# A change to a kernel

A Trainium2 kernel in raw Bass. Each change is traced through the code before it is run; then its result is given, and at the end why.

## The inputs

The reference program's inputs, by name, type and shape:

~~~text
x: float32 [2, 128, 256]
ctx_1024: float32 [2, 2048, 128]
mask_BxS2_bf1: bool [2, 2048]
L0_xattn_Wq: float32 [256, 2048]
L0_xattn_Wk: float32 [128, 1024]
L0_xattn_Wv: float32 [128, 1024]
L0_xattn_Wo: float32 [2048, 256]
L0_attn_w_qkv: float32 [256, 768]
L0_attn_w_out: float32 [256, 256]
L0_attn_q_gain: float32 [16]
L0_ffn_router_weight: float32 [8, 256]
L0_ffn_router_bias: float32 [8]
L0_ffn_gate_up_proj: float32 [8, 256, 512]
L0_ffn_gate_up_proj_bias: float32 [8, 512]
L0_ffn_down_proj: float32 [8, 256, 256]
L0_ffn_down_proj_bias: float32 [8, 256]
~~~

## The kernel

This version passes the check below. Parts that the changes do not touch are left out, as marked.

~~~python
import concourse.bass as bass
from concourse import mybir
from contextlib import ExitStack
import math
def perceiver_block(nc, x, ctx, ctxT, mask, Wq, WkT, WvT, Wo, w_qkv, w_out, q_gain, router_wT_, router_b,
                    gate_up, gate_up_biasT, down, down_bias, rope, out):
    f32, i32, f32r, bf16, u8 = mybir.dt.float32, mybir.dt.int32, mybir.dt.float32r, mybir.dt.bfloat16, mybir.dt.uint8
    f16 = mybir.dt.float16
    ALU, ACT, AX = mybir.AluOpType, mybir.ActivationFunctionType, mybir.AxisListType
    P = 128
    B, T, D = x.shape
    DV, KEYS = ctxT.shape[0], ctxT.shape[2]
    DC = D // P
    H = Wo.shape[1]
    G = WkT.shape[1]
    KB = KEYS // P
    PAIRS = B * G
    SH = 16
    SD = D // SH
    E, TWO_I = gate_up.shape[0], gate_up.shape[2]
    IC = TWO_I // 2 // P
    SCALE = 1.0 / math.sqrt(P)
    MASKED = 2.0 ** 100
    CAUSAL = -3.0e38
    LN_EPS, UNIT_EPS = 1e-5, 1e-6
    SHIFT, TOP, TINY = 10.0, 14, 2.0 ** -100
    EXP_BITS, ONE_EXP = 0x7F800000, float(1 << 23)
    ROOT_BITS = float(0x5F3759DF)
    ALPHA, LIMIT = 1.702, 7.0
    es = ExitStack()
    with es:
        at = {"next": (nc.sbuf_base + 63) // 64 * 64}
        def size(dt):
            return {f32: 4, f32r: 4, bf16: 2, f16: 2, u8: 1}[dt]
# ... lines 35 to 47 left out
        def region(nbytes):
            start = at["next"]
            at["next"] += nbytes
            return lambda skip=0: {"next": start + skip, "end": start + nbytes}
        def sem(name):
            return es.enter_context(nc.semaphore(name))
# ... lines 54 to 100 left out
        QUARTER = KEYS // 2
# ... lines 102 to 130 left out
        EA, DA = 3, 2
# ... lines 132 to 147 left out
        def per_row(name, shape, dt, piece, skip):
            out_ = []
            for b in range(B):
                o = r_ctx((2 * piece + b) * part + skip)
                out_.append(sb(f"{name}{b}", [P] + shape, dt, o))
                assert o["next"] <= r_ctx()["next"] + (2 * piece + b + 1) * part, name
            return out_
# ... lines 155 to 157 left out
        sq = per_row("sq", [2 * D], f32, 1, 0)
        res = per_row("res", [D], f32, 1, 0)
        hT1 = per_row("hT1", [DC * P], f32, 1, 2048)
# ... lines 161 to 167 left out
        yT = per_row("yT", [DC * P], f32, 1, 7168)
# ... lines 169 to 173 left out
        hT2 = per_row("hT2", [DC, T], f32, 3, 6144)
# ... lines 175 to 182 left out
        rank = per_row("rank", [E], f32, 1, 1120)
# ... lines 184 to 186 left out
        ps = es.enter_context(nc.psum_tensor("ps", [P, 8 * 512], f32))
        def bank(k, n=512):
            return ps[:, 512 * k:512 * k + n]
# ... lines 190 to 207 left out
        u_ready, u_hi_ready, u_lo_ready, proj_ready, proj_added = sem("u_ready"), sem("u_hi_ready"), sem("u_lo_ready"), sem("proj_ready"), sem("proj_added")
# ... lines 209 to 212 left out
        AHEAD = 5
        def task_in(at):
            k = at - 1 + AHEAD
            return k if at >= 1 and k < len(prep) else None
        def task_bank(k):
            return 2 + (k - 1) % 4
        def engines_of(task):
            kind, n = task
            return {"hT": ("hT",), "q": ("act",), "qp": ("dve",)}[kind]
        def ctxT_part(j):
            keys = slice(j % 4 * 512, (j % 4 + 1) * 512)
            return tuple(w[:, j // 4, keys] for w in (ctxT_s, ctxT_hi, ctxT_lo))
        def ctx_part(j):
            blocks = slice(j % 4 * 4, j % 4 * 4 + 4)
            raw = ctx_s[:, j // 4 * KB + j % 4 * 4:j // 4 * KB + j % 4 * 4 + 4, :]
            return raw, ctx16_hi[j // 4][:, blocks, :], ctx16_lo[j // 4][:, blocks, :]
        def evacuated(task):
            e = engines_of(task)[-1]
            if e == "hT":
                return hT_copied, 2
            upto = prep[:prep.index(task) + 1]
            return (prep_act if e == "act" else prep_dve), sum(e in engines_of(t) for t in upto)
        n_act = sum("act" in engines_of(t) for t in prep)
        n_dve = sum("dve" in engines_of(t) for t in prep)
        HT_BANKS = (0, 6)
        WPRIME_AT = (14, 16, 18, 20, 22, 26, 30, 34)
        def each_pair(body):
            for m in range(PAIRS + 3):
                body(m)
        def wait_above(eng, s, value):
            if value > 0:
                eng.wait_ge(s, value)
        ROUND_AT, SPLIT_AT = [(), (36, 38, 40, 42)], [(), (37, 39, 41, 43)]
        ABS_AT = [(), (44, 46, 48, 50)]
        UP_AT, SPREAD_AT = (1, 51), (3, 55)
        SCALE_AT, LOW_AT = [(5, 7, 9, 11), (56, 58, 60, 62)], [(6, 8, 10, 12), (57, 59, 61, 63)]
        POWER_BANK, SCALED_BANK = (7, 5), (6, 4)
        def ctx_step(at, table):
            for b in range(B):
                if at in table[b]:
                    return 4 * b + table[b].index(at)
            return None
        def live(p):
            return 0 <= p < PAIRS
        def norm_count(n, b):
            return b if n == 0 else B + 2 * b + n - 1
        def norm_stats(dve, n, b, src):
            k = norm_count(n, b)
            dve.bn_stats(ln_st[:, n, b, :], src).then_inc(ln_stat, 1)
            dve.wait_ge(ln_stat, k + 1)
            dve.bn_aggr(ln_mv[:, n, b, :], ln_st[:, n, b, :]).then_inc(ln_aggr, 1)
            dve.wait_ge(ln_aggr, k + 1)
            dve.tensor_scalar(ln_ve[:, n, b:b + 1], ln_mv[:, n, b, 1:2], LN_EPS, None, ALU.add).then_inc(ln_var, 1)
        def norm_root(pool, n, b):
            k = norm_count(n, b)
            pool.wait_ge(ln_var, k + 1)
            pool.tensor_tensor(ln_rs[:, n, b:b + 1], ln_ve[:, n, b:b + 1], minus_half[:, 0:1], ALU.pow).then_inc(ln_rstd, 1)
        def norm_apply(dve, n, b, src, dst):
            k = norm_count(n, b)
            dve.wait_ge(ln_rstd, k + 1)
            dve.tensor_scalar(dst, src, ln_mv[:, n, b, 0:1], ln_rs[:, n, b:b + 1], ALU.subtract, ALU.mult).then_inc(ln_out, 1)
        s_ = {name: sem(name) for name in (
            "qk_copied", "rotated", "even_ready", "root_y", "norm_gain", "qkz_clear", "qk_final", "qk_pe",
            "squares", "v_pe", "v_ready", "self_nb", "self_exp", "self_pT", "self_y", "pT_copied",
            "yT_ready", "gap", "gap_exp", "gu_pe", "up_clip", "gate_min", "glu", "tanh_ready", "res_added",
            "root_u", "att_sum", "x1_ready", "norm_a", "norm_sums", "self_scores", "self_max", "att_inv",
            "x1_half", "self_inv", "self_sum", "inv_spread", "inv_turned", "inv_copied",
# ... lines 280 to 283 left out
        A_BANK, B_BANK = 2, 3
        S_BANK = [(2, 3, 2, 3), (2, 3, 4, 5)]
        T_BANK = [(2, 2, 2, 2), (2, 4, 5, 2)]
        R_BANK = 4
        S_SETS = [{0: (0, 1), 2: (2, 3)}, {0: (0, 1, 2, 3)}]
        Y_SETS = {1: (0, 1), 3: (2, 3)}
        def before_in(bank_, *lists):
            return [max([g + 1 for g, k in enumerate(banks) if k == bank_], default=0) for banks in lists]
        def run_steps(eng, step, steps):
            for name, n in steps:
                step(eng, name, n)
# ... lines 295 to 306 left out
        EXPERTS_0 = [
            (("gu", 0), "pe", 51), (("raw", 0), "act", 54), (("clip", 0), "dve", 55), (("tanh", 0), "act", 56),
            (("gu", 1), "pe", 53), (("glu", 0), "dve", 57), (("raw", 1), "act", 57), (("clip", 1), "dve", 59),
            (("bias", 0), "pe", 61), (("att_inv", 1), "dve", 61), (("x1", 1), "dve", 63), (("x1b", 1), "dve", 63),
            (("down", 0), "pe", 64)]
        def beside(eng, m, i):
            return [(name, 0) if isinstance(name, str) else name
                    for name, e, slot in SELF_0 + EXPERTS_0 if e == eng and m == G + 2 + slot // 8 and i == slot % 8] \
                if isinstance(m, int) else []
        LAST, HALF_BANK = B * E - 1, 4
        def expert_of(n):
            return min(n, LAST)
        def inner_of(n):
            return [n - LAST] if n >= LAST else list(range(IC))
        def inner_cols(n):
            return slice(inner_of(n)[0] * T, (inner_of(n)[-1] + 1) * T)
        def gu_bank(n):
            return bank(HALF_BANK if n > LAST else n % 2)
        def run_tail(eng, step, names):
            run_steps(eng, step, [(name, 1) if isinstance(name, str) else name for name in names])
        def rotate(eng, name, b):
            if name == "rope":
# ... lines 329 to 331 left out
                HD = SD // 2
# ... lines 333 to 353 left out
        def pool_step(pool, name, b):
            if name == "x1":
                pool.wait_ge(u_ready, G * (b + 1))
                pool.memset(vz[b][:, :, :], 0.0)
                pool.memset(qkz[b][:, :, :], 0.0).then_inc(s_("qkz_clear"), 1)
            elif name == "root1":
                norm_root(pool, 1, b)
            elif name == "proj":
                norm_root(pool, 2, b)
            elif name in ("unit", "rope"):
                rotate(pool, name, b)
        def act_step(act, name, b):
            def copy_out(wait_for, dst, src, done):
                act.wait_ge(s_(wait_for), b + 1)
                act.activation(dst, src, ACT.Copy).then_inc(s_(done), 1)
            if name == "hT1":
                copy_out("hT1_pe", hT1[b][:, :], bank(A_BANK, DC * P), "hT1_ready")
            elif name == "sq":
                act.wait_ge(s_("qk_pe"), b + 1)
                act.activation(sq[b][:, :], bank(B_BANK), ACT.Square).then_inc(s_("squares"), 1)
            elif name == "qk":
                act.wait_ge(s_("qk_pe"), b + 1)
                act.activation(qk_c[b][:, :], bank(B_BANK), ACT.Copy).then_inc(s_("qk_copied"), 1)
            elif name == "v":
# ... lines 378 to 383 left out
                last.then_inc(s_("v_ready"), 1)
            elif name == "qkTa":
                copy_out("qkTa_pe", qkT[b][:, 0:4, :], bank(A_BANK), "qkTa_ready")
            elif name == "qkTb":
                copy_out("qkTb_pe", qkT[b][:, 4:6, :], bank(B_BANK, 2 * P), "qkTb_ready")
            elif name[0] == "S":
                g = int(name[1])
                act.wait_ge(s_("self_nb"), 4 * b + g + 1)
                for n in range(4 * g, 4 * g + 4):
# ... lines 393 to 398 left out
            elif name[0] == "T":
                g = int(name[1])
                act.wait_ge(s_("self_pT"), 4 * b + g + 1)
                if g >= 2:
                    act.wait_ge(s_("self_y"), 4 * b + g - 1)
                act.activation(p1T[b][:, g % 2, :, :], bank(T_BANK[b][g]), ACT.Copy).then_inc(s_("pT_copied"), 1)
            elif name == "R":
                act.wait_ge(s_("inv_turned"), b + 1)
                act.activation(rT[b][:, :], bank(R_BANK, D), ACT.Copy).then_inc(s_("inv_copied"), 1)
            elif name == "hT2":
                copy_out("hT2_pe", hT2[b][:, :, :], bank(A_BANK, DC * P), "hT2_ready")
            elif name == "rank":
                act.wait_ge(s_("gap"), b + 1)
                act.activation(gap[b][:, 1:2], gap[b][:, 0:1], ACT.Exp).then_inc(s_("gap_exp"), 1)
            elif name == "raw":
                n = expert_of(b)
                k, e = n % 2, n % E
                act.wait_ge(s_("gu_pe"), b + 1)
                if n >= 2:
                    act.wait_ge(s_("up_clip"), n - 1)
                if n == 0:
                    act.wait_ge(p16_lo_ready, 4 * PAIRS)
                for j, dst, done in ((0, gate_r, "gate_raw"), (1, up_r, "up_raw")):
                    for ic in inner_of(b):
                        last = act.activation(dst[:, k, ic * T:(ic + 1) * T], gu_bank(b)[:, (j * IC + ic) * T:(j * IC + ic + 1) * T],
                                              ACT.Identity, bias=gu_biasT[:, ic, j, e:e + 1])
                    last.then_inc(s_(done), 1)
            elif name == "tanh":
                n = expert_of(b)
                act.wait_ge(s_("gate_min"), b + 1)
                if n >= 2:
                    act.wait_ge(s_("glu"), n - 1)
                act.activation(tanh_s[:, n % 2, inner_cols(b)], gate_s[:, n % 2, inner_cols(b)], ACT.Tanh, scale=ALPHA / 2)\
                    .then_inc(s_("tanh_ready"), 1)
            elif name == "store":
                store(act, 0)
        def store(act, b=B - 1):
            act.wait_ge(s_("res_added"), E * (b + 1))
            act.dma_start(out[b], res[b][:, :]).then_inc(out_stored, 16)
            if b == B - 1:
                act.wait_ge(out_stored, 16 * B)
        def newton(dve, b, k):
            y, s, u = norm_s[b][:, 2, :], norm_s[b][:, 1, :], norm_s[b][:, 0, :]
            dve.wait_ge(s_("root_y"), 4 * b + k + 1)
            dve.scalar_tensor_tensor(out=u, in0=y, scalar=-0.5, in1=y, op0=ALU.mult, op1=ALU.mult).then_inc(s_("root_u"), 1)
            dve.wait_ge(s_("root_u"), 6 * b + 2 * k + 1)
            dve.tensor_tensor(u, u, s, ALU.mult).then_inc(s_("root_u"), 1)
            dve.wait_ge(s_("root_u"), 6 * b + 2 * k + 2)
            dve.scalar_tensor_tensor(out=y, in0=u, scalar=1.5, in1=y, op0=ALU.add, op1=ALU.mult).then_inc(s_("root_y"), 1)
        def dve_step(dve, name, b):
            if name == "att_inv":
                dve.wait_ge(inv_ready, PAIRS)
                dve.wait_ge(attend_ready, b + 1)
                dve.tensor_scalar(att_inv[:, :], head_inv[:, (PAIRS - 1) % 2, :], attend[:, b:b + 1], None, ALU.mult)\
                    .then_inc(s_("att_inv"), 1)
            elif name == "x1":
                dve.wait_ge(proj_added, G if b == 0 else PAIRS - 1)
                dve.wait_ge(u_ready, G * (b + 1))
                dve.tensor_tensor(y1[b][:, :], att_acc[:, b, 0, :], att_acc[:, b, 1, :], ALU.add).then_inc(s_("att_sum"), 1)
            elif name == "x1b":
# ... lines 459 to 462 left out
            elif name == "stats1":
                dve.wait_ge(s_("x1_ready"), b + 1)
                if b == B - 1:
                    dve.wait_ge(proj_added, PAIRS)
                norm_stats(dve, 1, b, x1[b][:, :])
            elif name == "h1":
                norm_apply(dve, 1, b, x1[b][:, :], h1[b][:, :])
            elif name == "qk":
                dve.wait_ge(s_("squares"), b + 1)
                dve.tensor_reduce(norm_s[b][:, 0, :], sq[b][:, :].rearrange("p (h d) -> p h d", d=SD), AX.X, ALU.add).then_inc(s_("norm_a"), 1)
                dve.wait_ge(s_("norm_a"), b + 1)
                dve.tensor_scalar(norm_s[b][:, 1, :], norm_s[b][:, 0, :], UNIT_EPS, None, ALU.add).then_inc(s_("norm_sums"), 1)
# ... lines 475 to 477 left out
            elif name in ("inv0", "inv1", "inv2"):
                newton(dve, b, int(name[3]))
            elif name in ("unit", "rope"):
                rotate(dve, name, b)
            elif name[0] == "S":
                g = int(name[1])
                dve.wait_ge(consts_ready, 2)
                dve.wait_ge(s_("self_scores"), 4 * b + g + 1)
# ... lines 486 to 493 left out
            elif name[0] == "Z":
                g = int(name[1])
                dve.wait_ge(s_("self_exp"), 4 * b + g + 1)
                dve.tensor_reduce(stat_s[b][:, 2, 4 * g:4 * g + 4], sm1[b][:, 4 * g:4 * g + 4, :], AX.X, ALU.add).then_inc(s_("self_sum"), 1)
            elif name == "R":
# ... lines 499 to 508 left out
                last.then_inc(s_("inv_spread"), 1)
            elif name == "yT":
                dve.wait_ge(s_("inv_copied"), b + 1)
                dve.wait_ge(s_("self_y"), 4 * b + 4)
                dve.tensor_tensor(yT[b][:, :], bank(B_BANK, DC * P), rT[b][:, :], ALU.mult).then_inc(s_("yT_ready"), 1)
            elif name == "proj":
                dve.wait_ge(s_("self_proj"), b + 1)
                dve.tensor_tensor(x2[b][:, :], x1[b][:, :], bank(B_BANK, D), ALU.add).then_inc(s_("x2_ready"), 1)
            elif name == "stats2":
                dve.wait_ge(s_("x2_ready"), b + 1)
                norm_stats(dve, 2, b, x2[b][:, :])
            elif name == "h2":
                norm_apply(dve, 2, b, x2[b][:, :], h1[b][:, :])
            elif name == "router":
                dve.wait_ge(s_("router_ready"), b + 1)
                dve.tensor_tensor(lg[b][:, :], bank(B_BANK, E), router_bb[:, :], ALU.add).then_inc(s_("lg"), 1)
# ... lines 525 to 531 left out
                dve.tensor_tensor(gap[b][:, 0:1], top[b][:, 1:2], top[b][:, 0:1], ALU.subtract).then_inc(s_("gap"), 1)
            elif name == "rank":
                dve.wait_ge(s_("cmp"), b + 1)
                dve.tensor_tensor(cmp_b[b][:, :, :], cmp_b[b][:, :, :], lower[:, :, :], ALU.mult).then_inc(s_("before"), 1)
                dve.wait_ge(s_("before"), b + 1)
                dve.tensor_tensor(cmp_a[b][:, :, :], cmp_a[b][:, :, :], cmp_b[b][:, :, :], ALU.add).then_inc(s_("above"), 1)
                dve.wait_ge(s_("above"), b + 1)
                dve.tensor_reduce(rank[b][:, :], cmp_a[b][:, :, :], AX.X, ALU.add).then_inc(s_("ranked"), 1)
            elif name == "weigh":
                dve.wait_ge(s_("gap_exp"), b + 1)
                dve.tensor_scalar(gap[b][:, 2:3], gap[b][:, 1:2], 1.0, None, ALU.add).then_inc(s_("gap_one"), 1)
                dve.wait_ge(s_("ranked"), b + 1)
                dve.tensor_scalar(pick[b][:, 0, :], rank[b][:, :], 1.0, gap[b][:, 1:2], ALU.is_equal, ALU.mult).then_inc(s_("second"), 1)
                dve.wait_ge(s_("gap_one"), b + 1)
                dve.reciprocal(gap[b][:, 3:4], gap[b][:, 2:3]).then_inc(s_("gap_inv"), 1)
                dve.wait_ge(s_("second"), b + 1)
                dve.scalar_tensor_tensor(out=pick[b][:, 1, :], in0=rank[b][:, :], scalar=0.0, in1=pick[b][:, 0, :],
                                         op0=ALU.is_equal, op1=ALU.add).then_inc(s_("both"), 1)
                dve.wait_ge(s_("gap_inv"), b + 1)
# ... lines 551 to 556 left out
            elif name == "bias":
                dve.wait_ge(s_("bias_ready"), b + 1)
                dve.tensor_tensor(res[b][:, :], bank(B_BANK, D), x2[b][:, :], ALU.add).then_inc(s_("res_init"), 1)
            elif name == "clip":
                n, cols = expert_of(b), inner_cols(b)
                k = n % 2
# ... lines 563 to 567 left out
                dve.tensor_scalar(up_c[:, k, cols], up_r[:, k, cols], LIMIT, -LIMIT, ALU.min, ALU.max).then_inc(s_("up_clip"), 1)
            elif name == "glu":
                n, cols = expert_of(b), inner_cols(b)
                k = n % 2
                dve.wait_ge(s_("tanh_ready"), b + 1)
                dve.scalar_tensor_tensor(out=glu_s[:, k, cols], in0=tanh_s[:, k, cols], scalar=1.0, in1=gate_s[:, k, cols],
                                         op0=ALU.add, op1=ALU.mult).then_inc(s_("glu"), 1)
                dve.wait_ge(s_("glu"), b + 1)
                dve.wait_ge(s_("up_clip"), b + 1)
                if n >= 2:
# ... lines 578 to 590 left out
        def pe_step(pe, name, b):
            if name == "hT1":
                pe.wait_ge(ln_out, norm_count(1, b) + 1)
                if b > 0:
# ... lines 595 to 597 left out
                mm.then_inc(s_("hT1_pe"), 1)
            elif name == "qk":
                if b == 0:
                    pe.wait_ge(attn_w_in, 32)
# ... lines 602 to 604 left out
                for c in range(DC):
                    mm = pe.matmul(bank(B_BANK), hT1[b][:, c * P:(c + 1) * P], w_qkv_s[:, c, 0:2 * D], start=(c == 0), stop=(c == DC - 1))
                mm.then_inc(s_("qk_pe"), 1)
            elif name == "v":
                for c in range(DC):
                    mm = pe.matmul(bank(A_BANK, D), hT1[b][:, c * P:(c + 1) * P], w_qkv_s[:, c, 2 * D:3 * D], start=(c == 0), stop=(c == DC - 1))
                mm.then_inc(s_("v_pe"), 1)
            elif name in ("qkTa", "qkTb"):
                pe.wait_ge(s_("qk_final"), b + 1)
                if name == "qkTa":
                    pe.wait_ge(s_("v_ready"), b + 1)
                for n in range(4) if name == "qkTa" else range(4, 6):
                    dst = bank(A_BANK if n < 4 else B_BANK)[:, n % 4 * P:(n % 4 + 1) * P]
                    mm = pe.transpose(dst, qkz[b][:, n // DC, n % DC * P:(n % DC + 1) * P], ident[:, :])
                mm.then_inc(s_(name + "_pe"), 1)
            elif name[0] == "S":
                group = S_SETS[b][int(name[1])]
                if group[0] == 0:
                    pe.wait_ge(s_("qkTa_ready"), b + 1)
# ... lines 624 to 635 left out
            elif name[0] == "T":
                g = int(name[1])
                pe.wait_ge(s_("self_exp"), 4 * b + g + 1)
                scores_before, before = before_in(T_BANK[b][g], S_BANK[b], T_BANK[b][:g])
# ... lines 640 to 651 left out
            elif name[0] == "Y":
                group = Y_SETS[int(name[1])]
                pe.wait_ge(s_("pT_copied"), 4 * b + group[-1] + 1)
                if group[0] == 0:
                    pe.wait_ge(s_("self_max"), 4 * b + before_in(B_BANK, S_BANK[b])[0])
                for r in range(4):
                    c, odd = r // 2, r % 2
                    for g in group:
# ... lines 660 to 663 left out
                        if r == 3:
                            mm.then_inc(s_("self_y"), 1)
            elif name == "proj":
                pe.wait_ge(s_("yT_ready"), b + 1)
                for c in range(DC):
                    mm = pe.matmul(bank(B_BANK, D), yT[b][:, c * P:(c + 1) * P], w_out_s[:, c, :], start=(c == 0), stop=(c == DC - 1))
                mm.then_inc(s_("self_proj"), 1)
            elif name == "hT2":
                pe.wait_ge(ln_out, norm_count(2, b) + 1)
                for c in range(DC):
                    mm = pe.transpose(bank(A_BANK)[:, c * P:(c + 1) * P], h1[b][:, c * P:(c + 1) * P], ident[:, :])
                mm.then_inc(s_("hT2_pe"), 1)
            elif name == "router":
                pe.wait_ge(s_("hT2_ready"), b + 1)
                for c in range(DC):
                    mm = pe.matmul(bank(B_BANK, E), hT2[b][:, c, :], router_wT[:, c, :], start=(c == 0), stop=(c == DC - 1))
                mm.then_inc(s_("router_ready"), 1)
            elif name == "gT":
                pe.wait_ge(s_("gates_ready"), b + 1)
                pe.transpose(ps[0:E, 512 * A_BANK:512 * A_BANK + P], gates[b][:, 0, :], ident[:, :]).then_inc(s_("gatesT"), 1)
            elif name == "bias":
                pe.wait_ge(s_("gatesT_copied"), b + 1)
                pe.wait_ge(down_b_in, 16)
                pe.matmul(bank(B_BANK, D), gatesT[b][0:E, :], down_b[:, :], start=True, stop=True).then_inc(s_("bias_ready"), 1)
            elif name == "gu":
                n = expert_of(b)
                row, e = n // E, n % E
                if row == 0:
                    pe.wait_ge(gu_in[e], 16)
                if e == 0:
                    pe.wait_ge(s_("hT2_ready"), row + 1)
                if n == 0:
                    pe.wait_ge(scores_drained, 8 * PAIRS)
                if n >= 2:
                    pe.wait_ge(s_("up_raw"), n - 1)
                w = gu_a[:, e] if e < EA else gu_b[:, e - EA] if e < E - 1 else gu_c[:, :, :]
                for ic in inner_of(b):
                    for j in range(2):
                        for c in range(DC):
                            lhs = w[:, c, ic * 2 * P:(ic + 1) * 2 * P].rearrange("p (i two) -> p two i", two=2)[:, j, :]
                            mm = pe.matmul(gu_bank(b)[:, (j * IC + ic) * T:(j * IC + ic + 1) * T], lhs, hT2[row][:, c, :],
                                           start=(c == 0), stop=(c == DC - 1))
                mm.then_inc(s_("gu_pe"), 1)
            elif name == "down":
                n = b
                row, e = n // E, n % E
                if row == 0:
                    pe.wait_ge(down_in[e], 16)
                if n < LAST:
                    pe.wait_ge(s_("act_ready"), n + 1)
                if n < 2:
                    pe.wait_ge(proj_added, PAIRS - 1 + n)
                if n >= 2:
                    pe.wait_ge(s_("res_added"), n - 1)
                w = down_a[:, e] if e < DA else down_b_[:, e - DA]
                for ic in range(IC):
                    if n == LAST:
                        pe.wait_ge(s_("act_ready"), LAST + ic + 1)
                    mm = pe.matmul(bank(6 + n % 2, D), act_s[:, n % 2, ic * T:(ic + 1) * T], w[:, ic, :],
                                   start=(ic == 0), stop=(ic == IC - 1))
                mm.then_inc(s_("down_ready"), 1)
        block = es.enter_context(nc.Block())
        @block.sync
        def _(sp):
            def wq_part(i):
                sp.dma_start(wq_s[:, i], Wq[:, i]).then_inc(wq_in[i], 16)
            def wk_part(i):
                sp.dma_start(wkT[:, i * G // 2:(i + 1) * G // 2, :], WkT[:, i * G // 2:(i + 1) * G // 2]).then_inc(wk_in[i], 16)
            def mask_part(b):
                sp.dma_start(mask_u8[b][:, :], mask[b].partition_broadcast(P)).then_inc(mask_in[b], 16)
            def ctx_load(b, turned):
                if turned:
                    sp.dma_start(ctxT_s[:, b, :], ctxT[:, b]).then_inc(ctx_in[2 * b], 16)
                else:
                    sp.dma_start(ctx_s[:, b * KB:(b + 1) * KB, :], ctx[:, b]).then_inc(ctx_in[2 * b + 1], 16)
            sp.dma_start(xt[:, :, :], x.rearrange("b t d -> t b d")).then_inc(x_in, 16)
            wq_part(0)
            wk_part(0)
# ... lines 742 to 748 left out
            mask_part(1)
            sp.dma_start(wvT[:, :, :], WvT).then_inc(wv_in, 16)
            for i in range(2):
                sp.dma_start(wo_s[i][:, :, :], Wo[:, i * H // 2:(i + 1) * H // 2]).then_inc(wo_in, 16)
            sp.dma_start(gu_biasT[:, :, :, :], gate_up_biasT).then_inc(small_in, 16)
            sp.dma_start(router_wT[:, :, :], router_wT_).then_inc(small_in, 16)
            sp.dma_start(router_bb[:, :], router_b.partition_broadcast(P)).then_inc(small_in, 16)
            sp.dma_start(gain_b[:, :], q_gain.partition_broadcast(P)).then_inc(small_in, 16)
            sp.dma_start(rope_s[:, :, :], rope).then_inc(small_in, 16)
            ctx_load(1, True)
            ctx_load(1, False)
            sp.dma_start(w_out_s[:, :, :], w_out.rearrange("(c p) n -> p c n", p=P)).then_inc(attn_w_in, 16)
            gu_v = gate_up.rearrange("e (c p) n -> p e c n", p=P)
            down_v = down.rearrange("e (c p) n -> p e c n", p=P)
            def gu_load(e):
                room = gu_a[:, e] if e < EA else gu_b[:, e - EA] if e < E - 1 else gu_c[:, :, :]
                sp.dma_start(room, gu_v[:, e]).then_inc(gu_in[e], 16)
            def down_load(e):
                sp.dma_start(down_a[:, e] if e < DA else down_b_[:, e - DA], down_v[:, e]).then_inc(down_in[e], 16)
            def turn(a, q, piece):
                h, half = q // 2, q % 2
                sp.wait_ge((p16_hi_ready, p16_lo_ready)[piece], 4 * a + q + 1)
                if a >= 2 and piece == 0:
                    sp.wait_ge(u_ready if half else half_read, a - 1)
                sp.dma_start_transpose(pT16[:, a % 2, piece, half * KB // 2:(half + 1) * KB // 2, h * P:(h + 1) * P],
                                       p16[:, q, piece, :]).then_inc(turned[q], 16)
            for a in range(PAIRS):
                if a == G - 1:
                    sp.wait_ge(wprime_pe, G)
                    sp.dma_start(w_qkv_s[:, :, :], w_qkv.rearrange("(c p) n -> p c n", p=P)).then_inc(attn_w_in, 16)
                if a in (G + 3, G + 5):
                    sp.wait_ge(q_split_ready, G)
                    gu_load((a - G - 3) // 2)
                for q in range(4):
                    for piece in range(2):
                        turn(a, q, piece)
            sp.wait_ge(q_split_ready, PAIRS)
            sp.wait_ge(scale_pe, B)
            sp.dma_start(down_b[:, :], down_bias).then_inc(down_b_in, 16)
            down_load(0)
            gu_load(2)
            down_load(1)
            for q in range(4):
                sp.wait_ge(turned[q], 32 * PAIRS)
            sp.wait_ge(u_ready, PAIRS - 1)
            for e in range(EA, E):
                gu_load(e)
                down_load(e - 1)
            down_load(E - 1)
        @block.gpsimd
        def _(pool):
            pool.memset(ident[:, :], 0.0).then_inc(pool_set, 1)
            pool.memset(minus_half[:, :], -0.5).then_inc(pool_set, 1)
            pool.memset(causal[:, :], 0.0).then_inc(pool_set, 1)
            pool.memset(lower[:, :, :], 1.0).then_inc(pool_set, 1)
            pool.wait_ge(pool_set, 4)
            pool.affine_select(out=ident[:, :], in_=ident[:, :], compare_op=ALU.not_equal, fill=1.0, base=0,
                               pattern=[[-1, P]], channel_multiplier=1).then_inc(ident_ready, 1)
            for b in range(B):
                norm_root(pool, 0, b)
            pool.affine_select(out=causal[:, :], in_=causal[:, :], compare_op=ALU.is_ge, fill=CAUSAL, base=0,
                               pattern=[[-1, P]], channel_multiplier=1).then_inc(consts_ready, 1)
            pool.affine_select(out=lower[:, :, :], in_=lower[:, :, :], compare_op=ALU.is_gt, fill=0.0, base=0,
                               pattern=[[1, E], [-1, E]], channel_multiplier=0).then_inc(consts_ready, 1)
            pool.memset(ones[:, :], 1.0).then_inc(ones_set, 1)
            def split_ctxT(j):
                raw, hi, lo = ctxT_part(j)
                pool.wait_ge(ctx_rounded, j + 1)
                pool.tensor_tensor(lo, raw, hi.bitcast(f32), ALU.subtract).then_inc(ctx_split, 1)
            def split_q(m):
                if m >= 2:
                    pool.wait_ge(scores_ready, 8 * (m - 1))
                if m < G:
                    s, v = evacuated(("qp", m))
                    pool.wait_ge(s, v)
                src = qp[:, m * 2 * P:(m + 1) * 2 * P]
                pool.tensor_copy(qs_hi[:, m % 2, :], src).then_inc(q_hi_ready, 1)
                pool.wait_ge(q_hi_ready, m + 1)
                pool.tensor_tensor(qs_lo[:, m % 2, :], src, qs_hi[:, m % 2, :].bitcast(f32), ALU.subtract).then_inc(q_split_ready, 1)
            def low_p16(p, q):
                pool.wait_ge(p16_hi_ready, 4 * p + q + 1)
                for n in range(2):
                    keys = slice(n * QUARTER // 2, (n + 1) * QUARTER // 2)
                    last = pool.tensor_tensor(p16[:, q, 1, keys], scores[:, q // 2, q % 2 * QUARTER:(q % 2 + 1) * QUARTER][:, keys],
                                              p16[:, q, 0, keys], ALU.subtract)
                last.then_inc(p16_lo_ready, 1)
# ... lines 835 to 840 left out
            def body(m):
# ... lines 842 to 850 left out
                if live(m):
                    low_p16(m, 0)
                    if m == G + 7:
                        run_steps(pool, pool_step, [("proj", 0)])
                    low_p16(m, 1)
                for i in range(8):
# ... lines 857 to 862 left out
            each_pair(body)
            run_tail(pool, pool_step, ("x1", "root1", "rope", "proj"))
        @block.tensor
        def _(pe):
            pe.wait_ge(ident_ready, 1)
            def keep_clock(count):
                for _ in range(count):
                    pe.matmul(bank(7, P), ident[:, :], ident[:, :], start=True, stop=True)
            def scale_rows(b):
                pe.wait_ge(ones_set, 1)
                pe.wait_ge(diag_ready, b + 1)
                pe.matmul(bank(POWER_BANK[b], P), ones[:, :], diag[:, :], start=True, stop=True).then_inc(scale_pe, 1)
# ... lines 875 to 908 left out
            def wprime_step(g):
                if g == 0:
                    pe.wait_ge(wo_in, 32)
                    pe.wait_ge(wv_in, 16)
                    pe.wait_ge(prep_act, n_act)
                    pe.wait_ge(prep_dve, n_dve)
                if g >= 2:
                    pe.wait_ge(wprime_lo, g - 1)
                for i in range(2):
                    h = 2 * g + i
                    mm = pe.matmul(bank(2 + g % 2)[:, i * D:(i + 1) * D], wvT[:, g, :], wo_s[h // (H // 2)][:, h % (H // 2), :], start=True, stop=True)
                mm.then_inc(wprime_pe, 1)
            def body(m):
# ... lines 922 to 926 left out
                for i in range(8):
# ... lines 928 to 948 left out
                    if live(p):
# ... lines 950 to 957 left out
                        for kb in (2 * t, 2 * t + 1):
                            hi, lo = (pT16[:, p % 2, piece, kb, :] for piece in range(2))
                            ch, cl = ctx16_hi[b][:, kb, :], ctx16_lo[b][:, kb, :]
                            pe.matmul(u_bank, ch, hi, start=(kb == 0), stop=False)
                            pe.matmul(u_bank, ch, lo, start=False, stop=False)
                            mm = pe.matmul(u_bank, cl, hi, start=False, stop=(kb == KB - 1))
                        if t % 4 == 3:
                            mm.then_inc(u_ready if t == 7 else half_read, 1)
                    if i == 2 and live(m - 3):
                        p = m - 3
                        pe.wait_ge(wprime_lo, min(p + 1, G))
                        pe.wait_ge(u_lo_ready, p + 1)
                        for h in range(2):
                            dst = bank(6 + p % 2)[:, h * D:(h + 1) * D]
                            cols = slice((p % G) * 2 * D + h * D, (p % G) * 2 * D + (h + 1) * D)
                            wh, wl = (w[:, :, :].rearrange("p h n -> p (h n)")[:, cols] for w in (wp_hi, wp_lo))
                            uh, ul = u_hi[:, h * P:(h + 1) * P], u_lo[:, h * P:(h + 1) * P]
                            pe.matmul(dst, uh, wh, start=True, stop=False)
                            pe.matmul(dst, uh, wl, start=False, stop=False)
                            mm = pe.matmul(dst, ul, wh, start=False, stop=True)
                        mm.then_inc(proj_ready, 1)
                    run_steps(pe, pe_step, beside('pe', m, i))
            each_pair(body)
            run_tail(pe, pe_step, [
                ("gu", 2), "hT1", "qk", ("gu", 3), ("gu", 4), "v", "qkTa", "qkTb", ("down", 1), "S0",
                ("gu", 5), ("gu", 6), "T0", "T1", ("down", 2), "T2", "Y1", "T3", "R", "Y3", ("down", 3), "proj",
                ("gu", 7), ("down", 4), "hT2", ("down", 5), "router", ("gu", 8), ("gu", 9), ("gu", 10), ("down", 6),
                "gT", ("gu", 11), ("down", 7), ("gu", 12), ("down", 8), "bias", ("gu", 13), ("down", 9),
                ("down", 10), ("gu", 14), ("down", 11), ("gu", 15), ("down", 12), ("gu", 16), ("down", 13),
                ("down", 14), ("down", 15)])
        @block.scalar
        def _(act):
            def round_ctxT(j):
                raw, hi, lo = ctxT_part(j)
                if j % 4 == 0:
                    act.wait_ge(ctx_in[j // 2], 16)
                if j == 4:
                    act.wait_ge(wprime_pe, G)
                act.activation(hi, raw, ACT.Copy).then_inc(ctx_rounded, 1)
            def add_abs(j):
                b, n = j // 4, j % 4
                raw, hi, lo = ctxT_part(j)
                if n:
                    act.wait_ge(abs_ready, j)
                act.activation(bank(POWER_BANK[b]), hi.bitcast(f32), ACT.Abs, accum_out=ctx_abs[:, b, n:n + 1]).then_inc(abs_ready, 1)
            def high_ctx16(j):
                raw, hi, lo = ctx_part(j)
                act.wait_ge(ctx_scaled, j + 1)
                act.activation(hi.rearrange("p k c -> p (k c)"), bank(SCALED_BANK[j // 4]), ACT.Copy).then_inc(ctx16_hi_ready, 1)
            def task_step(k):
                n = prep[k][1]
                act.wait_ge(prep_pe, k + 1)
                if n >= 2:
                    act.wait_ge(prep_pe, prep.index(("qp", n - 2)) + 1)
                act.activation(qT[:, n % 2, :], bank(task_bank(k)), ACT.Copy).then_inc(prep_act, 1)
            def exps_of(p, q):
                h, half = q // 2, q % 2
                act.wait_ge(nb_ready, 2 * p + h + 1)
                part = scores[:, h, half * QUARTER:(half + 1) * QUARTER]
                act.activation(part, part, ACT.Exp, bias=neg_max[:, p % 2, h:h + 1], scale=SCALE,
                               accum_out=row_sum[:, p % 2, q:q + 1]).then_inc(exps, 1)
            def high_p16(p, q):
                act.wait_ge(exps, 4 * p + q + 1)
                if p >= 1:
                    act.wait_ge(turned[q], 32 * p)
                act.activation(p16[:, q, 0, :], scores[:, q // 2, q % 2 * QUARTER:(q % 2 + 1) * QUARTER], ACT.Copy).then_inc(p16_hi_ready, 1)
# ... lines 1024 to 1034 left out
            def body(m):
                if m == 1:
                    act.wait_ge(small_in, 16 * 5)
                for i in range(8):
# ... lines 1039 to 1042 left out
                        g = WPRIME_AT.index(at)
                        act.wait_ge(wprime_pe, g + 1)
                        act.activation(wp_hi[:, 2 * g:2 * g + 2, :].rearrange("p g c -> p (g c)"), bank(2 + g % 2), ACT.Copy)\
                            .then_inc(wprime_hi, 1)
                    p, q = (m, i // 2 - 2) if i >= 4 else (m - 1, 2 + i // 2)
                    if live(p):
                        if i % 2 == 0:
                            exps_of(p, q)
                        else:
                            high_p16(p, q)
                    if (j := ctx_step(at, ROUND_AT)) is not None:
                        round_ctxT(j)
                    if (j := ctx_step(at, ABS_AT)) is not None:
                        act.wait_ge(ctx_rounded, j + 1)
                        add_abs(j)
                    if (j := ctx_step(at, SCALE_AT)) is not None:
                        high_ctx16(j)
                    if i == 7 and live(m - 2):
                        p = m - 2
                        act.wait_ge(u_ready, p + 1)
                        act.activation(u_hi[:, :], bank(6 + p % 2, 2 * P), ACT.Copy, scale=ctx_down[:, p // G:p // G + 1]).then_inc(u_hi_ready, 1)
                    run_steps(act, act_step, beside('act', m, i))
            each_pair(body)
            run_tail(act, act_step, [
                "hT1", ("raw", 2), ("tanh", 1), "sq", "qk", ("raw", 3), "v", ("tanh", 2), "qkTa", "qkTb", ("raw", 4),
                ("tanh", 3), "S0", "S1", "S2", "T0", "T1", "S3", "T2", "T3", ("tanh", 4), "R", ("raw", 5),
                ("raw", 6), ("tanh", 5), ("raw", 7), "hT2", ("tanh", 6), ("tanh", 7), ("raw", 8), ("raw", 9), "rank",
                ("tanh", 8), ("raw", 10), ("tanh", 9), ("raw", 11), ("tanh", 10), ("raw", 12), ("tanh", 11),
                ("raw", 13), ("store", 0), ("tanh", 12), ("raw", 14), ("tanh", 13), ("tanh", 14), ("raw", 15),
                ("raw", 16), ("tanh", 15), ("tanh", 16)])
            store(act)
        @block.vector
        def _(dve):
            dve.memset(att_acc[:, :, :, :], 0.0).then_inc(acc_clear, 1)
            dve.wait_ge(x_in, 16)
            for b in range(B):
                norm_stats(dve, 0, b, xt[:, b, :])
            for b in range(B):
                norm_apply(dve, 0, b, xt[:, b, :], h0[:, b, :])
            dve.wait_ge(prep_pe, prep.index(("hT", 0)) + 1)
            dve.tensor_copy(hT0[:, 0, :], bank(HT_BANKS[0], B * T)).then_inc(hT_copied, 1)
            def power(b):
                col = slice(b, b + 1)
                dve.wait_ge(abs_ready, 4 * (b + 1))
                dve.tensor_reduce(ctx_sum[:, col], ctx_abs[:, b, :], AX.X, ALU.add).then_inc(sum_ready, 1)
                dve.wait_ge(sum_ready, b + 1)
                dve.tensor_scalar(ctx_max[:, col], ctx_sum[:, col], TINY, None, ALU.max).then_inc(sum_kept, 1)
                dve.wait_ge(sum_kept, b + 1)
                dve.tensor_scalar(ctx_exp[:, col].bitcast(i32), ctx_max[:, col].bitcast(i32), EXP_BITS, None, ALU.bitwise_and)\
                    .then_inc(exp_ready, 1)
                dve.wait_ge(exp_ready, b + 1)
# ... lines 1094 to 1100 left out
            def scale_ctx(j):
                b = j // 4
                raw, hi, lo = ctx_part(j)
                dve.wait_ge(scale_pe, b + 1)
                dve.wait_ge(ctx_in[2 * b + 1], 16)
                if j % 4:
                    dve.wait_ge(ctx16_lo_ready, j)
                dve.tensor_tensor(bank(SCALED_BANK[b]).rearrange("p (k c) -> p k c", k=4), raw,
                                  bank(POWER_BANK[b], P).unsqueeze(1).broadcast_to([P, 4, P]), ALU.mult).then_inc(ctx_scaled, 1)
            def low_ctx16(j):
                raw, hi, lo = ctx_part(j)
                dve.wait_ge(ctx16_hi_ready, j + 1)
                dve.tensor_tensor(lo.rearrange("p k c -> p (k c)"), bank(SCALED_BANK[j // 4]), hi.rearrange("p k c -> p (k c)"), ALU.subtract)\
                    .then_inc(ctx16_lo_ready, 1)
            def mask_step(b):
                dve.wait_ge(mask_in[b], 16)
                dve.tensor_scalar(mask_bias[:, b, :], mask_u8[b][:, :], 1.0, MASKED, ALU.subtract, ALU.mult).then_inc(mask_ready, 1)
            def task_step(k):
                n = prep[k][1]
                dve.wait_ge(prep_pe, k + 1)
                for b in range(B):
                    last = dve.tensor_copy(qp[:, (b * G + n) * 2 * P:(b * G + n + 1) * 2 * P].rearrange("p (h t) -> p h t", h=2),
                                           bank(task_bank(k)).rearrange("p (h b t) -> p h b t", h=2, b=B)[:, :, b, :])
                last.then_inc(prep_dve, 1)
# ... lines 1125 to 1129 left out
            def add_head(p, h):
# ... lines 1131 to 1136 left out
                src = bank(6 + par)[:, h * D:(h + 1) * D]
                if p == PAIRS - 1:
                    if h == 0:
                        dve.wait_ge(s_("att_inv"), 1)
# ... lines 1141 to 1184 left out
                        dve.tensor_tensor(wp_lo[:, 2 * g:2 * g + 2, :].rearrange("p g c -> p (g c)"), bank(2 + g % 2),
                                          wp_hi[:, 2 * g:2 * g + 2, :].rearrange("p g c -> p (g c)").bitcast(f32), ALU.subtract)\
                            .then_inc(wprime_lo, 1)
                    if task_in(at) and prep[task_in(at)][0] == "qp":
                        task_step(task_in(at))
                    if at == 9:
                        mask_step(1)
                    if m == G and i == 0:
                        dve.wait_ge(mask_ready, B)
                    if at in UP_AT:
                        power(UP_AT.index(at))
                    if (j := ctx_step(at, LOW_AT)) is not None:
                        low_ctx16(j)
                    if (j := ctx_step(at, SCALE_AT)) is not None:
                        scale_ctx(j)
                    if i == 0 and live(m - 3):
                        p = m - 3
                        dve.wait_ge(u_hi_ready, p + 1)
                        dve.scalar_tensor_tensor(out=u_lo[:, :], in0=bank(6 + p % 2, 2 * P), scalar=ctx_down[:, p // G:p // G + 1],
                                                 in1=u_hi[:, :].bitcast(f32), op0=ALU.mult, op1=ALU.subtract).then_inc(u_lo_ready, 1)
                    run_steps(dve, dve_step, beside('dve', m, i))
            each_pair(body)
            run_tail(dve, dve_step, [
                "stats1", ("bias", 0), "h1", ("clip", 2), "qk", "inv0", "inv1", "inv2", "unit", ("glu", 1),
                ("glu", 2), ("clip", 3), ("add", 0), ("add", 1), "S0", "S1", "S2", "S3", "Z0", "Z1", ("clip", 4),
                "Z2", "Z3", "R", ("glu", 3), ("glu", 4), "yT", ("add", 2), ("clip", 5), ("add", 3), "proj", "stats2",
                ("glu", 5), "h2", ("clip", 6), ("add", 4), ("add", 5), ("glu", 6), "router", ("clip", 7),
                ("clip", 8), "rank", ("glu", 7), "weigh", "gT", ("add", 6), ("clip", 9), ("glu", 8), ("glu", 9),
                ("clip", 10), ("clip", 11), ("add", 7), "bias", ("glu", 10), ("clip", 12), ("add", 8), ("add", 9),
                ("glu", 11), ("glu", 12), ("add", 10), ("clip", 13), ("clip", 14), ("glu", 13), ("add", 11),
                ("clip", 15), ("add", 12), ("glu", 14), ("clip", 16), ("glu", 15), ("add", 13), ("glu", 16),
                ("add", 14), ("add", 15)])
_INS = ['x', 'ctx_1024', 'ctx_turned', 'mask_BxS2_bf1', 'L0_xattn_Wq', 'L0_xattn_Wk', 'L0_xattn_Wv', 'L0_xattn_Wo', 'L0_attn_w_qkv',
        'L0_attn_w_out', 'L0_attn_q_gain', 'L0_ffn_router_weight', 'L0_ffn_router_bias', 'L0_ffn_gate_up_proj',
        'L0_ffn_gate_up_proj_bias', 'L0_ffn_down_proj', 'L0_ffn_down_proj_bias']
def _laid_out(inputs, width=128):
    import numpy as _np
    a = {name: _np.asarray(inputs[name]) for name in inputs}
    ctx, wq, wo = a['ctx_1024'], a['L0_xattn_Wq'], a['L0_xattn_Wo']
    batch, keys, dv = ctx.shape
    a['ctx_1024'] = ctx.reshape(batch, keys // width, width, dv).transpose(2, 0, 1, 3)
    a['ctx_turned'] = ctx.transpose(2, 0, 1)
    a['L0_xattn_Wq'] = wq.reshape(wq.shape[0] // width, width, 4, wq.shape[1] // 4).transpose(1, 2, 0, 3)
    for name in ('L0_xattn_Wk', 'L0_xattn_Wv'):
        a[name] = a[name].reshape(dv, -1, width).transpose(2, 1, 0)
    a['L0_xattn_Wo'] = wo.reshape(-1, width, wo.shape[1]).transpose(1, 0, 2)
    router, bias = a['L0_ffn_router_weight'], a['L0_ffn_gate_up_proj_bias']
    a['L0_ffn_router_weight'] = router.reshape(router.shape[0], -1, width).transpose(2, 1, 0)
    a['L0_ffn_gate_up_proj_bias'] = bias.reshape(bias.shape[0], -1, width, 2).transpose(2, 1, 3, 0)
    return a
_OUTS = [((2, 128, 256), 'float32')]
def _rope_table(tokens=128, width=16, base=10000.0):
    import numpy as _np
    half = width // 2
    freq = _np.float32(base) ** (-_np.arange(half, dtype=_np.float32) / _np.float32(half))
    theta = _np.arange(tokens, dtype=_np.float32)[:, None] * freq[None, :]
    c, s = _np.cos(theta), _np.sin(theta)
    return _np.stack([_np.concatenate([c, c], 1), _np.concatenate([-s, s], 1)], 1).astype(_np.float32)
def kernel(**inputs):
# ... lines 1244 to 1250 left out
    for name in _INS + ['rope']:
# ... lines 1252 to 1255 left out
        args.append(nc.dram_tensor(f"in_{name}_dram", a.shape, _mybir.dt.from_np(a.dtype), kind="ExternalInput").ap())
    for i, (shape, dtype) in enumerate(_OUTS):
        dt = _mybir.dt.from_np(_np.dtype(dtype))
        args.append(nc.dram_tensor(f"out_{i}_dram", shape, dt, kind="ExternalOutput").ap())
# ... lines 1260 to 1264 left out
~~~

## The check

Each version is built for the chip and then run in the instruction-level simulator with its race detector on. The run must end, and the outputs must be finite and agree with the reference within bounds. A version can fail by a data race, a semaphore race, a deadlock, NaN or inf, wrong values, a read of memory that it has not written, or a refusal by the build. The simulator fills memory that was never written with NaN and refuses most reads of bytes that still belong to an earlier tile.

## Change 1, to the kernel above

~~~diff
--- before.py
+++ after.py
@@ -685,7 +685,7 @@
                 pe.wait_ge(s_("gatesT_copied"), b + 1)
                 pe.wait_ge(down_b_in, 16)
                 pe.matmul(bank(B_BANK, D), gatesT[b][0:E, :], down_b[:, :], start=True, stop=True).then_inc(s_("bias_ready"), 1)
-            elif name == "gu":
+            elif name in ("gu", "gu0", "gu1"):
                 n = expert_of(b)
                 row, e = n // E, n % E
                 if row == 0:
@@ -697,13 +697,14 @@
                 if n >= 2:
                     pe.wait_ge(s_("up_raw"), n - 1)
                 w = gu_a[:, e] if e < EA else gu_b[:, e - EA] if e < E - 1 else gu_c[:, :, :]
-                for ic in inner_of(b):
+                for ic in inner_of(b) if name == "gu" else [int(name[2])]:
                     for j in range(2):
                         for c in range(DC):
                             lhs = w[:, c, ic * 2 * P:(ic + 1) * 2 * P].rearrange("p (i two) -> p two i", two=2)[:, j, :]
                             mm = pe.matmul(gu_bank(b)[:, (j * IC + ic) * T:(j * IC + ic + 1) * T], lhs, hT2[row][:, c, :],
                                            start=(c == 0), stop=(c == DC - 1))
-                mm.then_inc(s_("gu_pe"), 1)
+                if name != "gu0":
+                    mm.then_inc(s_("gu_pe"), 1)
             elif name == "down":
                 n = b
                 row, e = n // E, n % E
@@ -788,13 +789,19 @@
             down_load(0)
             gu_load(2)
             down_load(1)
+            sp.wait_ge(u_ready, PAIRS - 1)
+            gu_load(EA)
+            gu_load(EA + 1)
             for q in range(4):
                 sp.wait_ge(turned[q], 32 * PAIRS)
-            sp.wait_ge(u_ready, PAIRS - 1)
-            for e in range(EA, E):
-                gu_load(e)
-                down_load(e - 1)
-            down_load(E - 1)
+            down_load(EA - 1)
+            gu_load(EA + 2)
+            down_load(EA)
+            gu_load(EA + 3)
+            for e in range(EA + 1, E):
+                down_load(e)
+                if e == EA + 1:
+                    gu_load(E - 1)
         @block.gpsimd
         def _(pool):
             pool.memset(ident[:, :], 0.0).then_inc(pool_set, 1)
@@ -979,9 +986,9 @@
                     run_steps(pe, pe_step, beside('pe', m, i))
             each_pair(body)
             run_tail(pe, pe_step, [
-                ("gu", 2), "hT1", "qk", ("gu", 3), ("gu", 4), "v", "qkTa", "qkTb", ("down", 1), "S0",
-                ("gu", 5), ("gu", 6), "T0", "T1", ("down", 2), "T2", "Y1", "T3", "R", "Y3", ("down", 3), "proj",
-                ("gu", 7), ("down", 4), "hT2", ("down", 5), "router", ("gu", 8), ("gu", 9), ("gu", 10), ("down", 6),
+                ("gu", 2), "hT1", ("gu0", 3), "qk", ("gu1", 3), "v", ("gu", 4), ("gu", 5), "qkTa", "qkTb", ("down", 1), "S0",
+                ("gu", 6), ("down", 2), "T0", "T1", ("down", 3), "T2", "Y1", "T3", ("down", 4), "R", "Y3", ("down", 5), "proj",
+                ("gu", 7), "hT2", ("down", 6), "router", ("gu", 8), ("gu", 9), ("gu", 10),
                 "gT", ("gu", 11), ("down", 7), ("gu", 12), ("down", 8), "bias", ("gu", 13), ("down", 9),
                 ("down", 10), ("gu", 14), ("down", 11), ("gu", 15), ("down", 12), ("gu", 16), ("down", 13),
                 ("down", 14), ("down", 15)])
@@ -1064,9 +1071,9 @@
                     run_steps(act, act_step, beside('act', m, i))
             each_pair(body)
             run_tail(act, act_step, [
-                "hT1", ("raw", 2), ("tanh", 1), "sq", "qk", ("raw", 3), "v", ("tanh", 2), "qkTa", "qkTb", ("raw", 4),
-                ("tanh", 3), "S0", "S1", "S2", "T0", "T1", "S3", "T2", "T3", ("tanh", 4), "R", ("raw", 5),
-                ("raw", 6), ("tanh", 5), ("raw", 7), "hT2", ("tanh", 6), ("tanh", 7), ("raw", 8), ("raw", 9), "rank",
+                "hT1", ("raw", 2), ("tanh", 1), "sq", "qk", ("raw", 3), "v", ("tanh", 2), ("raw", 4), "qkTa", "qkTb",
+                ("tanh", 3), ("raw", 5), ("tanh", 4), "S0", "S1", "S2", "T0", "T1", ("raw", 6), "S3", "T2", "T3", ("tanh", 5), "R",
+                ("tanh", 6), ("raw", 7), "hT2", ("tanh", 7), ("raw", 8), ("raw", 9), "rank",
                 ("tanh", 8), ("raw", 10), ("tanh", 9), ("raw", 11), ("tanh", 10), ("raw", 12), ("tanh", 11),
                 ("raw", 13), ("store", 0), ("tanh", 12), ("raw", 14), ("tanh", 13), ("tanh", 14), ("raw", 15),
                 ("raw", 16), ("tanh", 15), ("tanh", 16)])
@@ -1206,9 +1213,9 @@
             each_pair(body)
             run_tail(dve, dve_step, [
                 "stats1", ("bias", 0), "h1", ("clip", 2), "qk", "inv0", "inv1", "inv2", "unit", ("glu", 1),
-                ("glu", 2), ("clip", 3), ("add", 0), ("add", 1), "S0", "S1", "S2", "S3", "Z0", "Z1", ("clip", 4),
-                "Z2", "Z3", "R", ("glu", 3), ("glu", 4), "yT", ("add", 2), ("clip", 5), ("add", 3), "proj", "stats2",
-                ("glu", 5), "h2", ("clip", 6), ("add", 4), ("add", 5), ("glu", 6), "router", ("clip", 7),
+                ("glu", 2), ("clip", 3), ("add", 0), ("glu", 3), ("clip", 4), "S0", "S1", "S2", "S3", ("add", 1), "Z0", "Z1", ("clip", 5),
+                ("glu", 4), "Z2", "Z3", "R", ("add", 2), ("add", 3), ("glu", 5), "yT", ("clip", 6), ("add", 4), "proj", "stats2",
+                ("glu", 6), "h2", ("add", 5), ("clip", 7), "router",
                 ("clip", 8), "rank", ("glu", 7), "weigh", "gT", ("add", 6), ("clip", 9), ("glu", 8), ("glu", 9),
                 ("clip", 10), ("clip", 11), ("add", 7), "bias", ("glu", 10), ("clip", 12), ("add", 8), ("add", 9),
                 ("glu", 11), ("glu", 12), ("add", 10), ("clip", 13), ("clip", 14), ("glu", 13), ("add", 11),
~~~

### Trace

1. Diff in order.
   - `pe_step`: "gu" now also answers to "gu0" and "gu1". It runs one `ic` for those and skips the `gu_pe` increment for "gu0". Touches PSUM bank `n % 2`.
   - SP tail: `u_ready >= PAIRS-1` and the loads of gu 3 and 4 move ahead of the `turned` waits. The remaining gu and down loads are reordered. Touches `gu_b`, `gu_c`, `down_b_`, `gu_in`, `down_in`.
   - PE tail: gu 3 is split around "qk"; gu 4 and 5 and down 2 to 6 move.
   - ACT tail: raw 4 to 6 and tanh 4 to 6 move.
   - DVE tail: glu 3 to 6, clip 4 to 6 and add 1 to 5 move.

2. Does the split cover every inner chunk? The output shape gives T=128 and D=256, so DC=2. `down` walks `range(IC)`, and tail steps 15 and 16 are `[n - LAST]`, that is 0 and 1, so IC=2. "gu0" takes `int(name[2])`=0 and "gu1" takes 1. Together they write columns (j*2+ic)*128 for j, ic in {0,1}, all 512 columns of bank 1. `w` and `lhs` are formed as before, and no earlier printed branch of `pe_step` tests a name starting with "g".

3. Can `raw` 3 read bank 1 too soon? It waits `gu_pe >= 4`. Increments are gu 0, 1, 2, then gu1 3; "gu0" adds none, so the fourth comes after both halves. The Trainium skill's TensorE page says matmuls start and complete in program order, so this increment also covers the "gu0" matmuls.

4. Does the interruption harm accumulation? Each (j, ic) group closes with `stop=(c == DC - 1)` before the next opens. Clearing written-bits in bank 1 at a "gu1" start leaves data intact, as the PSUM page of the Trainium skill states. "qk" between the halves writes bank 3. "gu0" 3 waits `up_raw >= 2`, so raw 1 has left bank 1.

5. SP loads, totals first. Old: gu 3..7, down 2..7. New: gu 3, 4; down 2; gu 5; down 3; gu 6; then e=4: down 4 and gu 7 (`e == EA + 1`); down 5, 6, 7. With E=8 (tail runs to LAST=15, B=2), each is loaded once, on its own semaphore. No consumer lacks its load.

6. What do gu 3 and 4 overwrite? They go to `gu_b[:, 0]` and `gu_b[:, 1]`, now without `turned[q] >= 32*PAIRS`. If `gu_b` shared bytes with `p16`, the last transposes could still be reading them. Its placement is in omitted lines. `u_ready >= PAIRS-1` remains in front of the loads; it proves that PE has finished with the `pT16` slot of pair PAIRS-2, and that this pair's transposes landed. `gu_c` and all `down_b_` loads still follow both waits. The printed lines therefore show no overlap, and none can be ruled out for `gu_b`.

7. Could SP block? `u_ready >= PAIRS-1` needs the transposes of pair PAIRS-2, issued earlier in the SP loop. PE's first tail step needing these loads is gu 3, later than the u work. No cycle.

8. Tail, first part. PE gu 2 needs raw 0; "gu0" 3 needs raw 1; both run in the paired body. ACT raw 2 needs `gu_pe` 3 and `up_clip` 1. PE "gu1" 3 comes before "v", and ACT raw 3 before "v", matching. PE gu 4 needs raw 2 and gu 5 needs `up_raw` 4, raw 3, which ACT issues before "v". ACT raw 4 needs clip 2, which DVE issues before "qk". No wait looks back to the later `qkTa`.

9. Middle. ACT tanh 3 needs clip 3; DVE clip 3 needs raw 3. DVE glu 3 needs tanh 3; it stores to slot 1 of `act_s`, whose last reader is down 1. PE issues down 1 after "qkTb", needing glu 1. raw 5 needs clip 3; tanh 4 needs clip 4, placed after glu 3 on DVE, whose tanh 3 is earlier on ACT. PE "S0" is behind down 1 only, so DVE "S0" is fed.

10. Does down 3 stop the transposes? It waits `act_ready >= 4` (glu 3) and `res_added >= 2` (add 1). DVE add 1 follows "S3", which needs scores only, and PE issues down 1 earlier. Down 2 needs glu 2 and add 0, both earlier. DVE glu 4 follows Z1 and clip 5; tanh 4 and raw 5 are ahead of ACT "S0". Down 2, the reader of its `act_s` slot, is ahead of PE "T0".

11. Down 4 sits before PE "R" and needs `res_added >= 3`, add 2, behind DVE "Z3" and "R". Z3 needs ACT "S3", which is behind ACT "T1" and raw 6. PE issues T1 before down 3 and gu 6 before that; raw 6 needs clip 4. Part of DVE "R" is left out, but it produces `inv_spread` for PE "R", so nothing in the passing order can make it wait on PE "R" or later. T3 and Y1 already precede down 4. The chain ends.

12. Down 5 needs glu 5 and add 3, both before DVE "yT". tanh 5 follows ACT "T3", needing PE T3 and Y1, ahead of down 4. DVE "yT" needs PE "Y3" and ACT "R", fed by PE R; both precede down 5. clip 6 then feeds tanh 6, and glu 6 has down 4 before it.

13. Last moved trip. gu 7 needs raw 5. ACT raw 7 precedes "hT2"; PE gu 7 precedes "hT2". Down 6 needs glu 6 and `res_added >= 5`, add 4, both before h2. gu 10 needs raw 8, which needs clip 6; clip 7 precedes DVE "router" and lets tanh 7 go. glu 7 has down 5 behind it, add 6 has down 6, and down 7 needs add 5 and glu 7. From there the old order resumes.

14. Are two-slot buffers reused safely? raw n waits `up_clip >= n-1`, tanh n waits `glu >= n-1`, down n waits `res_added >= n-1`. On DVE, clip 4, 5, 6, 7 follow glu 2, 3, 4, 5, so `gate_s` and `up_c` are consumed in issue order. The omitted clip and glu waits keep their thresholds, and each producer still comes earlier. The steps of row 1 keep their relative order, so the shared bytes of `sq[1]` and `res[1]` see no new sequence.

15. Weighing: no cycle, count mismatch or bank clash appears in the printed code. The riskiest access is the early write of `gu_b[:, 0:2]`; the printed line guarding it is `sp.wait_ge(u_ready, PAIRS - 1)`, sufficient if those bytes belong to the freed `pT16` slot, which the omitted layout decides. A race there is the leading alternative. The forecast is a pass.

Verdict before the run: it passes the check (chance of passing: 84 in 100).

### Result

The version passed the check.

## Why change 1 passed

A near version deadlocked:

~~~text
DeadlockException: Deadlock detected!
simulate(): machine quiescent with 11 timeline(s) still parked — deadlock:
  Core 0: DVE waits for ACT, ACT waits for PE, PE waits for DVE.
  Core 0: DVE is stuck at I-4771 (TensorScalarPtr, kernel.py:573): tanh_ready (Sem209) is 6 and must be >= 7. ACT I-3550 (Activation, kernel.py:431) would add 1, but comes 2 instructions after I-3547, where ACT is stuck; 10 more instructions would add to it.
  Core 0: ACT is stuck at I-3547 (Activation, kernel.py:368): hT2_pe (Sem251) is 1 and must be >= 2. PE I-2824 (Matmult, kernel.py:674) would add 1, but comes 1 instruction after I-2823, where PE is stuck.
[cut]
~~~

From that version to this one:

~~~diff
--- before.py
+++ after.py
@@ -1074,5 +1074,5 @@
                 "hT1", ("raw", 2), ("tanh", 1), "sq", "qk", ("raw", 3), "v", ("tanh", 2), ("raw", 4), "qkTa", "qkTb",
                 ("tanh", 3), ("raw", 5), ("tanh", 4), "S0", "S1", "S2", "T0", "T1", ("raw", 6), "S3", "T2", "T3", ("tanh", 5), "R",
-                ("raw", 7), "hT2", ("tanh", 6), ("tanh", 7), ("raw", 8), ("raw", 9), "rank",
+                ("tanh", 6), ("raw", 7), "hT2", ("tanh", 7), ("raw", 8), ("raw", 9), "rank",
                 ("tanh", 8), ("raw", 10), ("tanh", 9), ("raw", 11), ("tanh", 10), ("raw", 12), ("tanh", 11),
                 ("raw", 13), ("store", 0), ("tanh", 12), ("raw", 14), ("tanh", 13), ("tanh", 14), ("raw", 15),
~~~

The easiest place to break is around "hT2" of row 1. On DVE this change moves `("glu", 6)` in front of "h2"; before, it stood after "h2". "glu" 6 waits `tanh_ready` for 7, which "tanh" 6 supplies. ACT "hT2" waits `hT2_pe` for 2, PE "hT2" waits `ln_out`, and DVE "h2" supplies that. So "tanh" 6 must stand ahead of "hT2" on ACT, as the passing list has it: `("tanh", 6), ("raw", 7), "hT2", ("tanh", 7)`.

The near version had `("raw", 7), "hT2", ("tanh", 6)`. Its message shows the loop: DVE stuck with `tanh_ready` at 6, ACT stuck with `hT2_pe` at 1, and PE waiting for DVE one instruction before the matmul that would add to `hT2_pe`. PE's wait is not printed in the message; likely it is the `ln_out` wait of "hT2".

In the passing order "tanh" 6 needs only `gate_min` 7, from "clip" 6, and `glu` 5. "clip" 6 stands before "proj" on DVE, ahead of "glu" 6, so nothing leads back. The rule comes from the code: each engine takes its list in order, and a wait must be met by a step not queued behind it.

The trace in hindsight. The forecast was right. Steps 8 to 13 decided it by following the queues, but step 12 stopped at "clip 6 then feeds tanh 6" and never placed "tanh" 6 ahead of ACT "hT2", the order that closes the real risk.

Step 2 is false in "no earlier printed branch of `pe_step` tests a name starting with "g"": `elif name == "gT":` is printed earlier; being an equality test, it catches no "gu" name.

Step 9 is false in "behind down 1 only": in the PE tail "S0" also follows "gu" 4, "gu" 5, "qkTa" and "qkTb".

Step 1 lists the moved DVE clips as 4 to 6 and leaves out "clip" 7, which the diff moves from after "router" to before it; step 13 uses its new place correctly.

Steps 6, 11 and 14 rested partly on left-out lines. The pass settles, for the simulator, the doubt of step 6 about the early loads into `gu_b`; on a chip it is not run.

To carry over. When a reordering moves a consumer ahead of a step that feeds another engine, as "glu" 6 ahead of "h2", check that its producer on the third engine also stands ahead of that engine's wait on the fed result.
